# A change to a kernel

A Trainium2 kernel in raw Bass. Each change is traced through the code before it is run; then its result is given, and at the end why.

## The inputs

The reference program's inputs, by name, type and shape:

~~~text
L0_attn_x: float32 [4, 512, 128]
L0_attn_w_qkv: float32 [384, 128]
L0_attn_b_qkv: float32 [384]
L0_attn_w_out: float32 [128, 128]
L0_attn_b_out: float32 [128]
L0_ffn_Wg: float32 [128, 8]
L0_ffn_W1: float32 [8, 128, 256]
L0_ffn_b1: float32 [8, 256]
L0_ffn_W2: float32 [8, 256, 128]
L0_ffn_b2: float32 [8, 128]
L0_c: float32 [4, 128]
L0_wmod: float32 [128, 768]
L1_attn_Wq: float32 [128, 128]
L1_attn_Wk: float32 [128, 128]
L1_attn_Wv: float32 [128, 128]
L1_attn_Wo: float32 [128, 128]
L1_attn_bo: float32 [128]
L1_attn_betas: float32 [1, 4, 1, 1]
L1_attn_mem: float32 [4, 32, 32]
L1_attn_z: float32 [4, 32, 1]
L1_ffn_Wqkv: float32 [6, 128, 3072]
L1_ffn_q_scale: float32 [6, 64]
L1_ffn_k_scale: float32 [6, 64]
L1_ffn_Wo: float32 [6, 1024, 128]
L1_ffn_ln_g: float32 [6, 128]
L1_ffn_ln_b: float32 [6, 128]
L1_ffn_W1: float32 [6, 128, 682]
L1_ffn_b1: float32 [6, 682]
L1_ffn_W2: float32 [6, 341, 128]
L1_ffn_b2: float32 [6, 128]
L1_c: float32 [4, 128]
L1_wmod: float32 [128, 768]
~~~

## The kernel

This version passes the check below. Parts that the changes do not touch are left out, as marked.

~~~python
import math
from contextlib import ExitStack
import numpy as np
import concourse.bass as bass
from concourse import mybir
F32 = mybir.dt.float32
F32R = mybir.dt.float32r
BF16 = mybir.dt.bfloat16
ALU = mybir.AluOpType
ACT = mybir.ActivationFunctionType
AX = mybir.AxisListType
P = 128
B = 4
S = 512
# ... lines 15 to 20 left out
DEPTH, HL, DL, WIN = 6, 16, 64, 32
INNER = HL * DL
PAIRS = HL // 2
DI = int(P * 4 * 2 / 3)
CH = [(0, P), (P, P), (2 * P, DI - 2 * P)]
FFC = len(CH)
# ... lines 27 to 31 left out
def shape_constants():
# ... lines 33 to 44 left out
    half = np.arange(0, DL, 2, dtype=f)
# ... lines 46 to 63 left out
class Chain:
    def __init__(self, eng, sem, base=0):
        self.eng, self.sem, self.base, self.n = eng, sem, base, 0
# ... lines 67 to 69 left out
    def mark(self, ins):
        ins.then_inc(self.sem, 1)
# ... lines 72 to 75 left out
NMAX = 2 * H0 * T
# ... lines 77 to 80 left out
def build(nc, ins, out):
    ctx = ExitStack()
    with ctx:
        def sb(name, shape, dt=F32):
            return ctx.enter_context(nc.sbuf_tensor(name, shape, dt))
        def here():
            return (nc.sbuf_base + 31) // 32 * 32
        def sem(name):
            return ctx.enter_context(nc.semaphore(name))
        ident = sb("ident", [P, P])
        biases_at = here()
# ... lines 92 to 112 left out
        wqkv_at = here()
        QstB = nc.alloc_sbuf_tensor_at("QstB", [P, G, S], F32R, offset=wqkv_at)
        KstB = nc.alloc_sbuf_tensor_at("KstB", [P, G, S], F32R, offset=wqkv_at + 4 * G * S)
        wqkv = sb("wqkv", [P, 3, INNER])
        w_lo = nc.alloc_sbuf_tensor_at("w_lo", [P, 3, INNER], F32R, offset=wqkv_at)
        w_hi = (sb("wq_hi", [P, INNER], F32R), sb("wk_hi", [P, INNER], F32R),
                nc.alloc_sbuf_tensor_at("wv_hi", [P, INNER], F32R, offset=biases_at))
        assert here() >= wqkv_at + 8 * G * S
# ... lines 121 to 127 stand in the diff
        lcol = sb("lcol", [P, DEPTH, 9])
        rtab = sb("rtab", [P, 4, T, DL])
# ... lines 130 to 138 stand in the diff
        mv = sb("mv", [P, T, 2])
        rstd = sb("rstd", [P, T])
        xs_hi = sb("xs_hi", [P, S], F32R)
        tmp = xcur[:, 1, :]
        slab_at = here()
        slab = sb("slab", [P, (2 * G + 2) * S])
        Qst = nc.alloc_sbuf_tensor_at("Qst", [P, G, S], F32R, offset=slab_at)
# ... lines 146 to 151 stand in the diff
                self.at = 0
            def take(self, *shape, part=P):
                n = int(np.prod(shape))
                v = arena[0:part, self.at:self.at + n]
                self.at += n
                assert self.at <= ARENA, self.at
                if len(shape) == 2:
                    v = v.rearrange("p (a b) -> p a b", b=shape[1])
                if len(shape) == 3:
                    v = v.rearrange("p (a b c) -> p a b c", b=shape[1], c=shape[2])
                return v
# ... lines 163 to 170 left out
        pt_at = a.at
# ... lines 172 to 183 left out
        setup.at = pt_at
# ... lines 185 to 211 left out
        xsF, hB = xcur[:, 0, :], hT[:, 0, :]
# ... lines 213 to 223 left out
        Ex = a.take(HL, 2 * WIN)
        mx = a.take(HL)
        sm = a.take(HL)
# ... lines 227 to 233 stand in the diff
        fin = rb.rearrange("p k n -> p (k n)").rearrange("p (b s) -> p b s", b=B)
        fout = ra.rearrange("p r k n -> p (r k n)")[:, 0:B * S].rearrange("p (b s) -> p b s", b=B)
        pj = ctx.enter_context(nc.psum_tensor("pj", [P, 2, S], F32))
# ... lines 237 to 247 left out
        ld_q, ld_k, ld_v, ld_wo, ld_ff = sem("ld_q"), sem("ld_k"), sem("ld_v"), sem("ld_wo"), sem("ld_ff")
# ... lines 249 to 280 left out
        qk_tr, qk_cp, sc_mm, t_sub, e_exp, ri_ok = (
            sem("qk_tr"), sem("qk_cp"), sem("sc_mm"), sem("t_sub"), sem("e_exp"), sem("ri_ok"))
        e_tr, on_ok, on_tr = sem("e_tr"), sem("on_ok"), sem("on_tr")
# ... lines 284 to 289 stand in the diff
            sem("lnb_in"), sem("lnb_var"), sem("lnb_rstd"), sem("lnb_norm"), sem("lnb_back"), sem("lnb_out"))
        masked, tab_ok = sem("masked"), sem("tab_ok")
        x_fin, f_tr, f_cp = sem("x_fin"), sem("f_tr"), sem("f_cp")
# ... lines 293 to 296 left out
        LNB = (lnb_in, lnb_var, lnb_rstd, lnb_norm, lnb_back, lnb_out, lnb_bn, lnb_ag)
# ... lines 298 to 312 left out
        def wait(eng, s_, v_):
            if v_ > 0:
                eng.wait_ge(s_, v_)
        block = ctx.enter_context(nc.Block())
        N_CONST = []
        NB = DEPTH * B
        NTILE = NB * T
        def LC(m, k, w=P):
            return lcol[0:w, m // B, k:k + 1]
        class Slot:
            def __init__(self, l, b, t):
# ... lines 324 to 327 left out
                self.later = 0 < l < DEPTH
# ... lines 329 to 345 left out
        TA, TZ, MY, MZ = NTILE - 2, NTILE - 1, NB - 2, NB - 1
# ... lines 347 to 351 left out
        def _(sp):
            def load(dst, src, late=0):
                sp.dma_start(dst, src, allow_slow_non_contiguous=True).then_inc((ld_const, ld_mid, ld_late)[late], 16)
                N_CONST.append(late)
            x_v = ins["L0_attn_x"].rearrange("b (t p) k -> b p t k", p=P)
            def load_x(b):
                sp.dma_start(rows(b), x_v[b]).then_inc(ld_x[b], 16)
# ... lines 359 to 368 left out
            sp.wait_ge(zeroed, 1)
            for j in range(2):
                for c in range(3):
                    load(bst[c * GW:(c + 1) * GW, 0, j, :],
                         ins["L0_attn_b_qkv"][j * P:(j + 1) * P].rearrange("(g r) -> r g", g=G), 1)
            load(bv[:, :], ins["L0_attn_b_qkv"][2 * P:3 * P].partition_broadcast(P), 1)
            load(bout[:, 0:1], ins["L0_attn_b_out"].unsqueeze(1), 1)
            load(bout[:, 1:2], ins["L1_attn_bo"].unsqueeze(1), 1)
            load(hm[:, :], ins["hm"], 1)
            load(alibi, ins["alibi"], 1)
            for b in range(1, B):
                load_x(b)
            load(wg[:, :], ins["L0_ffn_Wg"], 2)
            load(mw1, ins["L0_ffn_W1"].rearrange("e k h -> k e h"), 2)
            load(mw2, ins["L0_ffn_W2"].rearrange("e (c k) n -> k e c n", c=2), 2)
            for c in range(2):
                load(mb1[:, :, c], ins["L0_ffn_b1"][:, c * P:(c + 1) * P].rearrange("e k -> k e"), 2)
            load(mb2[:, :], ins["L0_ffn_b2"], 2)
            load(rev[:, :, :], ins["rev"], 2)
            load(causal, ins["causal"], 2)
            sp.wait_ge(zeroed, 3)
            for h in range(H1):
                load(memz[h * D1:(h + 1) * D1, h * D1:(h + 1) * D1], ins["L1_attn_mem"][h], 2)
                load(memz[h * D1:(h + 1) * D1, P + h:P + h + 1], ins["L1_attn_z"][h], 2)
            load(wmask[:, :, :], ins["wmask"], 2)
            load(rot[:, :, :, :], ins["rot"], 2)
            load(qks[:, 0, 0:DEPTH, :], ins["L1_ffn_q_scale"].partition_broadcast(P), 2)
            load(qks[:, 1, 0:DEPTH, :], ins["L1_ffn_k_scale"].partition_broadcast(P), 2)
            for k, n in enumerate(("L1_ffn_ln_g", "L1_ffn_ln_b", "L1_ffn_b2")):
                load(lcol[:, :, k], ins[n].rearrange("l k -> k l"), 2)
            for k, (o, n) in enumerate(CH):
                for part_ in range(2):
                    load(lcol[0:n, :, 3 + 3 * part_ + k],
                         ins["L1_ffn_b1"][:, part_ * DI + o:part_ * DI + o + n].rearrange("l k -> k l"), 2)
            w_v = ins["L1_ffn_Wo"].rearrange("l (p k) n -> l k p n", k=P)
            def qkv_weights(l, k):
                wait(sp, pj_mm, (l * (T * B) - 1) * 6 + 2 + 2 * k)
                sp.dma_start(wqkv[:, k, :],
                             ins["L1_ffn_Wqkv"][l:l + 1, :, k * INNER:(k + 1) * INNER]
                             .rearrange("a k n -> (a k) n")).then_inc(LD_W[k], 16)
            def wo_weights(l):
# ... lines 410 to 419 stand in the diff
                                 ).then_inc(ld_ff, 16)
            def windows(g, t):
                sp.wait_ge(v_cp, g * 2 + 2)
                wait(sp, o_mm, g - 1)
                for u in range(2):
                    f = slice(u * S, (u + 1) * S)
                    for w in range(1, G):
                        sp.dma_start(V2[u * DL:(u + 1) * DL, t % 2, w, :],
                                     Vt[(w - 1) * WIN:(w + 1) * WIN, t, f]).then_inc(v2_in[t % 2], 16)
                    sp.dma_start(V2[u * DL + WIN:(u + 1) * DL, t % 2, 0, :], Vt[0:WIN, t, f]
                                 ).then_inc(v2_in[t % 2], 16)
                    if t > 0:
                        sp.dma_start(V2[u * DL:u * DL + WIN, t % 2, 0, :], Vt[P - WIN:P, t - 1, f]
                                     ).then_inc(v2_in[t % 2], 16)
            def slot(s_):
                l, b, t, g = s_.l, s_.b, s_.t, s_.g
                if s_.later and b == 0 and t == 0:
                    qkv_weights(l, 2)
                layer_end = s_.ahead is not None and b == B - 1 and t == T - 1
                if layer_end:
                    qkv_weights(l + 1, 0)
                if s_.later and b == 0 and t == 2:
# ... lines 442 to 447 stand in the diff
                    ff_weights(l)
            def gate_spread(b):
                sp.wait_ge(s_ev, b + 1)
                sp.dma_start(gate_mem[b], sT[0:NE, :]).then_inc(gate_out, 16)
                if b == 0:
                    sp.wait_ge(pv_done, B * H0 // 4)
                if b >= 2:
                    sp.wait_ge(m_sc, (b - 1) * NE)
                sp.wait_ge(gate_out, b * 16 + 16)
                for n in range(TURNED, NE):
                    sp.dma_start(gate_rows[:, b % 2, n - TURNED, :], gate_mem[b, n].partition_broadcast(P)
# ... lines 459 to 461 left out
            sp.wait_ge(scores, B * H0 * T + 3 * H1 * T)
            for k in range(3):
                sp.dma_start(wqkv[:, k, :], ins["L1_ffn_Wqkv"][0, :, k * INNER:(k + 1) * INNER]
# ... lines 465 to 470 stand in the diff
            windows(TZ, T - 1)
            out_v = out.rearrange("b (t p) k -> b p t k", p=P)
            for b in range(B):
                sp.wait_ge(f_cp, b + 1)
                sp.dma_start(out_v[b], fout[:, b, :].rearrange("p (t k) -> p t k", k=P)).then_inc(st_out, 16)
            sp.wait_ge(st_out, 16 * B)
# ... lines 477 to 482 left out
        def _(pe):
            def mm(o, l, r, start=True, stop=True, **k):
                return nc.tensor.matmul(o, l, r, start=start, stop=stop, **k)
# ... lines 486 to 521 left out
            def stack(k, b, i, bank):
                mm(bank, wst[:, k, i % 2, i // 2, :], H(b)).then_inc(st_mm, 1)
# ... lines 524 to 535 left out
            def mem_query(b, bank):
                mm(bank, wT[:, 4, :], H(b)).then_inc(qk_mm, 1)
# ... lines 538 to 551 left out
            def out_project(k, b, bank):
                pe.wait_ge(of_ev, k * B + b + 1)
                mm(bank, wT[:, 4 * k + 3, :], OS[b % 2]).then_inc(prj, 1)
# ... lines 555 to 622 left out
            def first_layer(h):
# ... lines 624 to 626 left out
                if b < B - 1:
# ... lines 628 to 639 left out
                    for f, i in enumerate(FILL.get(r, ())):
                        if f == 0:
                            pe.wait_ge(st_lo, made(0, b + 1) + i)
                        else:
                            wait(pe, o_tok, h // 4 - 1)
# ... lines 645 to 670 left out
            def up(j):
                b, n = divmod(j, NE)
                for c in range(2):
                    if j >= 1:
                        pe.wait_ge(m_relu, j * 2 - 1 + c)
                    mm(pj[:, c], mw1[:, n, c * P:(c + 1) * P], H(b)).then_inc(m_h, 1)
# ... lines 677 to 834 left out
            def project(g, t, c):
                if c < 2:
                    wait(pe, v_cp, g * 2 - 1 + c)
# ... lines 838 to 843 left out
                mm(pj[:, c % 2], xs_lo[:, x_], w_hi[k][:, w_], start=False).then_inc(pj_mm, 1)
# ... lines 845 to 868 left out
            def window_scores(g, t, i):
# ... lines 870 to 872 left out
                for pr in range(4 * i, 4 * i + 4):
                    for u in range(2):
                        d = slice(u * DL, (u + 1) * DL)
                        for w in range(G):
                            last = mm(sc[w * WIN:(w + 1) * WIN, u, pr * 2 * WIN:(pr + 1) * 2 * WIN],
# ... lines 878 to 882 left out
            def values(n, g, t, i):
# ... lines 884 to 886 left out
                wait(pe, on_ok, g)
                for pr in range(4 * i, 4 * i + 4):
                    for u in range(2):
                        d = slice(u * DL, (u + 1) * DL)
                        for w in range(G):
                            q = slice(w * WIN, (w + 1) * WIN)
                            last = mm(oo[q, u, pr * DL:(pr + 1) * DL], PT[d, pr, q],
                                      V2[d, t % 2, w, pr * DL:(pr + 1) * DL], skip_group_check=True)
# ... lines 895 to 903 stand in the diff
                n2, t2 = (n, t - 2) if t >= 2 else (n - 1, t + 2)
                weighted_ = min(g - 2, NTILE)
# ... lines 906 to 929 left out
                def values_(i):
                    if i == 0 and s_.mw is not None:
                        pe.wait_ge(y_att, s_.mw * T + s_.iw + 1)
                    if i == 0 and t == 0 and m2 is not None:
                        pe.wait_ge(lnb_out, m2 + 1)
                    if i == 0 and t >= 1 and m2 is not None:
                        pe.wait_ge(ff_ev, m2 * FFC + t)
# ... lines 937 to 943 left out
                def wo_quarter(m, i):
                    pe.wait_ge(o_cp, (m * T + i + 1) * 2)
                    tok = slice(i * P, (i + 1) * P)
                    for p_ in range(PAIRS):
                        last = mm(oo[:, 1, tok], wo[:, p_, :], oT[:, p_, tok], start=(p_ == 0),
                                  stop=(p_ == PAIRS - 1))
# ... lines 950 to 955 stand in the diff
                    last.then_inc(w2_mm, 1)
                if b == 0 and t == 0:
                    pe.wait_ge(wl_ok[0], l + 1)
                queries(0)
                if s_.mw is not None:
                    if b == 0 and t == 3:
                        pe.wait_ge(ld_wo, l * 16 + 16)
                    if t >= 1 and m2 is not None:
                        pe.wait_ge(gelu_ev, m2 * FFC + t)
                    wait(pe, on_ok, g - 2)
                    wo_quarter(s_.mw, s_.iw)
                if t == 3 and m1 is not None:
                    pe.wait_ge(t_sub, g - 1)
                    pe.wait_ge(xs_f, m1 + 1)
# ... lines 970 to 975 left out
                if t == 3 and m2 is not None:
                    ff_down(m2)
# ... lines 978 to 1000 left out
                    window_scores(g - 1, (t - 1) % T, 0)
                if d_:
# ... lines 1003 to 1009 stand in the diff
                    pe.wait_ge(on_ok, g - 1)
                    norm_back(LNB, LNB_BANKS[1], m1)
# ... lines 1012 to 1021 left out
            def last_out_project(lo, hi):
                tok = slice(lo * P, hi * P)
                for p_ in range(PAIRS):
                    last = mm(oo[:, 0 if lo == 1 else 1, tok], wo[:, p_, :], oT[:, p_, tok], start=(p_ == 0),
                              stop=(p_ == PAIRS - 1))
                last.then_inc(wo_mm, 1)
            def last_down(m):
                for k, (o, w) in enumerate(CH):
                    pe.wait_ge(ff_ev, m * FFC + k + 1)
                    last = mm(LAST_DOWN[m], w2[0:w, k, :], fa[0:w, k, :], start=(k == 0), stop=(k == FFC - 1))
# ... lines 1032 to 1038 stand in the diff
                    pe.wait_ge(qk_cp, TZ * 4 + j + 1)
                    turn_probs(TA, j)
                values(NB - 1, TA, T - 2, 0)
# ... lines 1042 to 1058 left out
                ff_up(MY, 1, LAST_FF[MY][1])
# ... lines 1060 to 1064 left out
                pe.wait_ge(ff_ev, MY * FFC + 1)
                ff_up(MY, 2, LAST_FF[MY][2])
                pe.wait_ge(xs_f, MZ + 1)
# ... lines 1068 to 1074 stand in the diff
                last_down(MZ)
                final(B - 1)
            run_slots(slot)
            drain()
        @block.vector
        def _(ve):
            v = nc.vector
            def ln_stats(sems, bank, k, entered):
                if entered is not None:
# ... lines 1084 to 1091 left out
            def ln_apply(sems, bank, k):
                ve.wait_ge(sems[2], k + 1)
                for t in range(T):
                    last = v.tensor_scalar(xn[:, t, :], bank[:, t * P:(t + 1) * P], mv[:, t, 0:1],
                                           rstd[:, t:t + 1], ALU.subtract, ALU.mult)
# ... lines 1097 to 1117 left out
            v.tensor_tensor(cw[:, 2], cw[:, 0], cT[:, :, :], ALU.mult).then_inc(silu_d, 1)
# ... lines 1119 to 1157 left out
            def low(k, b, i, bank):
# ... lines 1159 to 1162 left out
                v.scalar_tensor_tensor(out=dst, in0=bank[q], scalar=bst[q, k, j, g_:g_ + 1],
                                       in1=dst, op0=ALU.add, op1=ALU.subtract).then_inc(st_lo, 1)
# ... lines 1165 to 1182 left out
            def elu_sum(b):
                ve.wait_ge(elu_e, b + 1)
                v.scalar_tensor_tensor(out=sqT, in0=qTs, scalar=0.0, in1=eq_, op0=ALU.max,
                                       op1=ALU.add).then_inc(elu_s, 1)
# ... lines 1187 to 1202 left out
            def mix(b):
# ... lines 1204 to 1210 left out
                v.tensor_tensor(o_, o_, AM(b), ALU.add).then_inc(mixed, 1)
            def add_out(k, b, bank):
# ... lines 1213 to 1216 left out
                v.tensor_tensor(X(b), X(b), tmp[:, :], ALU.add).then_inc(x_add, 1)
# ... lines 1218 to 1233 left out
            def heads(k, h0, h1, first, each):
                nh, hb, sbs, gb = places(k)
                bias = (alibi, causal)[k]
# ... lines 1237 to 1299 left out
            def route_in(b, bank):
# ... lines 1301 to 1303 left out
                v.tensor_tensor(R[0], lg, wide(0), ALU.subtract).then_inc(lg_sub, 1)
# ... lines 1305 to 1322 left out
            def route_out(b):
# ... lines 1324 to 1327 left out
                v.tensor_tensor(R[11 + b % 2], R[10], wide(5), ALU.mult).then_inc(routed, 1)
            def add_experts(b):
                ve.wait_ge(m_y, (b + 1) * NE)
                ch.do(v.tensor_scalar(tmp[:, :], oo[:, 0], modT[:, b, GB:GB + 1], None, ALU.mult))
                v.tensor_tensor(X(b), X(b), tmp[:, :], ALU.add).then_inc(x_add, 1)
            def experts():
                for j in range(NE * B):
# ... lines 1335 to 1350 left out
                    v.tensor_tensor(hsc[:, j % 2], hes[:, j % 2], gate.unsqueeze(1).broadcast_to([P, 2, S]),
                                    ALU.mult).then_inc(m_sc, 1)
# ... lines 1353 to 1454 left out
            def rotate(g, t, c):
                k, hf = c // 2, c % 2
                wait(ve, sum_ok, g * 2 + k - 1)
# ... lines 1458 to 1463 left out
                v.tensor_tensor(ra[:, t % 2, k, co].rearrange("p (h u d) -> p h u d", u=2, d=DL // 2), src,
                                tc_.unsqueeze(1).broadcast_to(wide), ALU.mult)
                v.tensor_tensor(rb[:, k, co].rearrange("p (h u d) -> p h u d", u=2, d=DL // 2),
                                src[:, :, ::-1, :], ts_.unsqueeze(1).broadcast_to(wide), ALU.mult
                                ).then_inc(rot_ev, 1)
            def lengths(g, c):
                k, hf = c // 2, c % 2
                v.tensor_reduce(ss[:, k, hf * PAIRS:(hf + 1) * PAIRS, 0],
                                sq[:, c % 2].rearrange("p (h d) -> p h d", d=DL), AX.X, ALU.add
                                ).then_inc(ss_ok, 1)
            def clamp(g, k):
                ve.wait_ge(ss_ok, g * 4 + 2 * k + 2)
                wait(ve, qk_rdy, g * 2 - 2 + k + 1)
                v.tensor_reduce(rr[:, k, :], ss[:, k, :, :], AX.X, ALU.max).then_inc(r_ok, 1)
            def soft1(g):
# ... lines 1479 to 1482 left out
                v.tensor_tensor(Tm.rearrange("p (a u) b -> p u a b", u=2),
                                sc[:, :, :].rearrange("p u (a b) -> p u a b", b=2 * WIN),
                                mx.rearrange("p (u a) -> p u a", u=2).unsqueeze(3)
                                .broadcast_to([P, 2, PAIRS, 2 * WIN]), ALU.subtract).then_inc(t_sub, 1)
            def row_sums(g):
                ve.wait_ge(e_exp, g + 1)
                v.tensor_reduce(sm, Ex, AX.X, ALU.add).then_inc(sm_ok, 1)
# ... lines 1490 to 1492 left out
            def weighted(g):
                ve.wait_ge(ri_ok, g + 1)
                wait(ve, on_tr, g * 2)
                ve.wait_ge(o_mm, g + 1)
                v.tensor_tensor(On.rearrange("p (a u d) -> p u a d", u=2, d=DL),
                                oo[:, :, :].rearrange("p u (a d) -> p u a d", d=DL),
                                ri.rearrange("p (a u) -> p u a", u=2).unsqueeze(3)
                                .broadcast_to([P, 2, PAIRS, DL]), ALU.mult).then_inc(on_ok, 1)
            def weights_low(l, k):
                ve.wait_ge(wh_ok[k], l + 1)
                v.tensor_tensor(w_lo[:, k, :], wqkv[:, k, :], w_hi[k][:, :], ALU.subtract).then_inc(wl_ok[k], 1)
            def ff_gate(m, k, bank):
# ... lines 1505 to 1511 stand in the diff
                def add_attention():
                    part = YT[:, s_.yw:s_.yw + P]
                    ve.wait_ge(wo_mm, s_.mw * T + s_.iw + 1)
                    v.tensor_tensor(part, oo[:, 1, s_.iw * P:(s_.iw + 1) * P], part, ALU.add).then_inc(y_att, 1)
                if b == 0 and t == 0:
                    ve.wait_ge(tab_ok, l * 2 + 1)
                wait(ve, qk_tr, (g - 2) * 4 + 2)
                if t >= 1 and m2 is not None:
                    ff_gate(m2, t - 1, oo)
                rotate(g, t, 0)
                if t == 3 and m1 is not None:
                    ln_stats(LNB, LNB_BANKS[0], m1, m1)
                if s_.mw is not None:
# ... lines 1525 to 1535 left out
                if t == 3 and m1 is not None:
                    ln_apply(LNB, LNB_BANKS[0], m1)
                if t == 3 and m2 is not None:
                    y = YT[:, s_.y2:s_.y2 + S]
                    ve.wait_ge(w2_mm, m2 + 1)
                    v.scalar_tensor_tensor(out=y, in0=sc[:, 0], scalar=LC(m2, 2), in1=y,
                                           op0=ALU.add, op1=ALU.add).then_inc(y_ff, 1)
                if b == 0 and t == 0:
                    ve.wait_ge(tab_ok, l * 2 + 2)
                wait(ve, qk_tr, (g - 2) * 4 + 4)
# ... lines 1546 to 1563 left out
            def final_sum(b):
# ... lines 1565 to 1567 left out
                v.scalar_tensor_tensor(out=fin[:, b, :], in0=YT[:, b * S:(b + 1) * S],
                                       scalar=modT[:, b, 6 + GB:7 + GB], in1=XT[:, b * S:(b + 1) * S],
                                       op0=ALU.mult, op1=ALU.add).then_inc(x_fin, 1)
# ... lines 1571 to 1573 left out
            def last_attention(lo, hi):
                b = (B - 1) * S
                part = YT[:, b + lo * P:b + hi * P]
                ve.wait_ge(wo_mm, MZ * T + lo + 1)
                v.tensor_tensor(part, oo[:, 0 if lo == 1 else 1, lo * P:hi * P], part, ALU.add).then_inc(y_att, 1)
            def last_sum(m):
                b = m % B * S
                ve.wait_ge(w2_mm, m + 1)
                v.scalar_tensor_tensor(out=YT[:, b:b + S], in0=LAST_DOWN[m], scalar=LC(m, 2),
                                       in1=YT[:, b:b + S], op0=ALU.add, op1=ALU.add).then_inc(y_ff, 1)
# ... lines 1584 to 1613 left out
        def _(ac):
            def act(o, i, f, **k):
                return nc.scalar.activation(o, i, f, **k)
# ... lines 1617 to 1623 left out
            def ln_finish(sems, bank, k, scale, bias, dst):
                ac.wait_ge(sems[4], k + 1)
                act(dst, bank, ACT.Identity, scale=scale, bias=bias).then_inc(sems[5], 1)
# ... lines 1627 to 1639 left out
            def mem_query(b, bank):
                ac.wait_ge(qk_mm, b + 1)
                act(qTs, bank, ACT.Copy).then_inc(qk_ev, 1)
# ... lines 1643 to 1645 left out
            def out_copy(k, b, bank):
                ac.wait_ge(of_tr, k * B + b + 1)
                act(OS[b % 2], bank, ACT.Copy).then_inc(of_ev, 1)
            def group_out(k, g):
# ... lines 1650 to 1653 left out
                act(OTs, oo[:, 0], ACT.Copy).then_inc(o_copied, 1)
            def heads(k, h0, h1, each):
                nh, hb, sbs, gb = places(k)
                for h in range(h0, h1 + 1):
                    for i in range(T):
# ... lines 1659 to 1670 left out
                        if h < h1:
# ... lines 1672 to 1675 left out
                            act(Pr[:, n % 4, 0:w], Ssb[:, n % 4, 0:w], ACT.Exp, scale=-1.0,
                                bias=nmax[:, n % NMAX:n % NMAX + 1], **kept).then_inc(probs, 1)
# ... lines 1678 to 1769 left out
            def weights_high(l, k):
                ac.wait_ge(LD_W[k], l * 16 + 16)
                act(w_hi[k][:, :], wqkv[:, k, :], ACT.Copy).then_inc(wh_ok[k], 1)
# ... lines 1773 to 1780 left out
            def table(g, l, k):
                ac.wait_ge(tabs, l + 1)
                wait(ac, rot_ev, g * 4 - 2 + 2 * k)
                act(rtab[:, 2 * k:2 * k + 2], rnext[:, 2 * k:2 * k + 2], ACT.Copy).then_inc(tab_ok, 1)
# ... lines 1785 to 1787 left out
            def copy_v(g, t, c):
                ac.wait_ge(pj_mm, g * 6 + c + 5)
                act(Vt[:, t, :].rearrange("p (u a d) -> p a u d", u=2, d=DL)[:, 4 * c:4 * c + 4],
                    pj[:, c].rearrange("p (a u d) -> p a u d", u=2, d=DL), ACT.Copy).then_inc(v_cp, 1)
# ... lines 1792 to 1796 left out
            def take_qk_part(g, t, j):
                ac.wait_ge(qk_tr, g * 4 + j + 1)
                src = tr[:, j % 2].rearrange("p (a b) -> p a b", b=DL)
                at = j % 2 * DL
                dst = qT[:, :, at:at + DL] if j < 2 else kT[:, :, WIN + t * P + at:WIN + t * P + at + DL]
                act(dst, src, ACT.Copy).then_inc(qk_cp, 1)
            def mask(g, t):
                wait(ac, t_sub, g)
                act(sc[:, :, :].rearrange("p u (a b) -> p (u a) b", b=2 * WIN),
                    wmask[:, 1 if t == 0 else 0, :].unsqueeze(1).broadcast_to([P, HL, 2 * WIN]), ACT.Copy
                    ).then_inc(masked, 1)
            def take_probs(g, j):
                ac.wait_ge(e_tr, g * 2 + j + 1)
                if j == 0:
                    wait(ac, o_mm, g)
                act(PT[:, 4 * j:4 * j + 4, :], tr[:, j].rearrange("p (a b) -> p a b", b=P), ACT.Copy
                    ).then_inc(pt_cp, 1)
            def take_out(g, t, j):
# ... lines 1815 to 1824 stand in the diff
                g2, t2 = g - 2, (t - 2) % T
                layer_end = s_.ahead is not None and b == B - 1 and t == T - 1
                wait(ac, ss_ok, g * 4 - 1)
# ... lines 1828 to 1830 left out
                if s_.later and b == 0 and t == 0:
                    weights_high(l, 1)
                    table(g, l, 1)
                if d_:
                    ac.wait_ge(t_sub, g - 1)
                    wait(ac, e_tr, g2 * 2)
                    wait(ac, sm_ok, g2)
# ... lines 1838 to 1840 left out
                wait(ac, ss_ok, g * 4)
# ... lines 1842 to 1850 left out
                if s_.later and b == 0 and t == 0:
# ... lines 1852 to 1860 left out
                if c_ and t == 3:
                    if m2 is not None:
                        ac.wait_ge(y_ff, m2 + 2)
                    if m1 is not None:
                        ac.wait_ge(lnb_norm, m1 + 1)
# ... lines 1866 to 1872 left out
                if s_.ahead is not None and t == 1:
# ... lines 1874 to 1876 left out
                    shifted(xs_hi, YT[:, s_.ahead:s_.ahead + S], 0, P).then_inc(xs_h, 1)
                if t == 2 and m1 is not None:
                    ac.wait_ge(y_att, m1 * T + T)
# ... lines 1880 to 1885 stand in the diff
                wait(ac, o_mm, g - T + 2)
                copy_v(g, t, 0)
                if t < 3 and m2 is not None:
                    function_tables(GELU_SET)
                if d_:
                    wait(ac, wo_mm, (g2 // T - 1) * T + t2 + 1)
                    take_out(g2, t2, 0)
                    take_out(g2, t2, 1)
                if t < 3 and m2 is not None:
                    gelu(m2, t, oo)
# ... lines 1896 to 1901 stand in the diff
                    take_qk_part(g, t, 0)
                    take_qk_part(g, t, 1)
            def drain():
# ... lines 1905 to 1916 left out
                ac.wait_ge(wo_mm, MY * T + T)
# ... lines 1918 to 1922 left out
                gelu(MY, 0, LAST_FF[MY][0])
                gelu(MY, 1, LAST_FF[MY][1])
                for j in range(2):
                    take_out(TZ, T - 1, j)
                ac.wait_ge(y_att, MZ * T + 3)
# ... lines 1928 to 1934 stand in the diff
        @block.gpsimd
        def _(gp):
            p_ = nc.gpsimd
            ch = Chain(gp, pool_c)
            p_.memset(bst[:, :, :, :], 0.0).then_inc(zeroed, 1)
            p_.memset(memz[:, :], 0.0).then_inc(zeroed, 1)
            p_.memset(lcol[:, :, :], 0.0).then_inc(zeroed, 1)
            ch.do(p_.memset(half_neg[:, :], -0.5))
            def power(sems, k):
                gp.wait_ge(sems[7], k + 1)
                p_.tensor_scalar(rstd[:, :], mv[:, :, 1], 1.0, EPS, ALU.mult, ALU.add).then_inc(sems[1], 1)
                gp.wait_ge(sems[1], k + 1)
                p_.tensor_tensor(rstd[:, :], rstd[:, :], half_neg[:, 0:T], ALU.pow).then_inc(sems[2], 1)
            def mask_heads():
                for h in range(B * H0):
# ... lines 1950 to 1955 left out
                    gp.wait_ge(st_lo, made(0, b) + 2 * g_ + 1)
                    if h >= 2:
                        gp.wait_ge(scores, (h - 1) * T)
                    p_.tensor_scalar(Qm[:, h % 2, :], QS[b % 2][:, g_, :], hm[:, hl % (H0 // G):hl % (H0 // G) + 1],
                                     1.0, ALU.mult, ALU.mult).then_inc(q_masked, 1)
            power(LNA, 0)
            gp.wait_ge(ld_mid, n_mid)
            mask_heads()
            for area in (xs_hi[:, 0:1].bitcast(F32), xs_lo[:, 0:1].bitcast(F32), xsF[:, 0:1],
                         qks[:, :, DEPTH, :]):
                p_.memset(area, 0.0).then_inc(zeroed, 1)
            for i in range(NORM_AT["B", B - 1], len(NORMS) - 2):
                power(LNA, i)
            gp.wait_ge(scores, B * (H0 + H1) * T)
            p_.memset(V2, 0.0).then_inc(zeroed, 1)
            def add_parts(g, t, k):
                gp.wait_ge(rot_ev, g * 4 + 2 * k + 2)
                r_ = ra[:, t % 2, k, :]
                p_.tensor_tensor(r_, r_, rb[:, k, :], ALU.add).then_inc(sum_ok, 1)
            def newton(g, k):
                gp.wait_ge(pow_ok, g * 2 + k + 1)
                p_.tensor_tensor(rl[:, k, :], rs[:, k, :], rs[:, k, :], ALU.mult).then_inc(newt, 1)
                gp.wait_ge(newt, g * 8 + 4 * k + 1)
                p_.tensor_tensor(rl[:, k, :], rl[:, k, :], rr[:, k, :], ALU.mult).then_inc(newt, 1)
                gp.wait_ge(newt, g * 8 + 4 * k + 2)
                p_.tensor_scalar(rl[:, k, :], rl[:, k, :], -0.5, 1.5, ALU.mult, ALU.add).then_inc(newt, 1)
                gp.wait_ge(newt, g * 8 + 4 * k + 3)
                p_.tensor_tensor(rs[:, k, :], rs[:, k, :], rl[:, k, :], ALU.mult).then_inc(newt, 1)
            def scaled(g, t, k):
                gp.wait_ge(sum_ok, g * 2 + k + 1)
                gp.wait_ge(newt, g * 8 + 4 * k + 4)
                r3 = ra[:, t % 2, k, :].rearrange("p (h d) -> p h d", d=DL)
                p_.tensor_tensor(r3, r3, rs[:, k, :].unsqueeze(2).broadcast_to([P, HL, DL]), ALU.mult
                                 ).then_inc(qk_rdy, 1)
            def low_half(k, y, lo, hi):
                gp.wait_ge(xs_h, k)
                hp = P // 2
                p_.tensor_tensor(xs_lo[0:hp, lo:hi], y[0:hp, lo:hi], xs_hi[0:hp, lo:hi], ALU.subtract
                                 ).then_inc(xs_m, 1)
                gp.wait_ge(xs_m, k)
                a_ = max(lo, 1)
                p_.tensor_tensor(xs_lo[hp:P, a_:hi], y[hp:P, a_ - 1:hi - 1], xs_hi[hp:P, a_:hi], ALU.subtract
                                 ).then_inc(xs_l, 1)
                gp.wait_ge(xs_l, k)
# ... lines 2000 to 2005 stand in the diff
                    qv = qks[:, k, l:l + 1, :]
                    p_.tensor_tensor(rnext[:, 2 * k], rot[:, 2 * k], qv.broadcast_to([P, T, DL]), ALU.mult)
                    for u in range(2):
                        h_ = slice(u * DL // 2, (u + 1) * DL // 2)
                        o_ = slice((1 - u) * DL // 2, (2 - u) * DL // 2)
                        last = p_.tensor_tensor(rnext[:, 2 * k + 1, :, h_], rot[:, 2 * k + 1, :, h_],
                                                qks[:, k, l:l + 1, o_].broadcast_to([P, T, DL // 2]), ALU.mult)
                last.then_inc(tabs, 1)
            def slot(s_):
                l, b, t, n, g = s_.l, s_.b, s_.t, s_.n, s_.g
                if t == 3 and s_.m1 is not None:
                    power(LNB, s_.m1)
# ... lines 2018 to 2023 stand in the diff
                if t == 0:
                    low_half(n * 2 + 2, YT[:, s_.y0:s_.y0 + S], P, S)
                if s_.ahead is not None and t == 1:
# ... lines 2027 to 2029 left out
                if s_.ahead is not None and b == B - 1 and t == T - 1:
                    weights_low(l + 1, 0)
# ... lines 2032 to 2037 stand in the diff
                    weights_low(l + 1, 1)
            weights_low(0, 0)
            weights_low(0, 1)
            gp.wait_ge(wl_ok[0], 1)
            low_half(1, YT[:, 0:S], 0, P)
            gp.wait_ge(pv_done, B // 2 * 10)
            p_.memset(kT[:, :, 0:WIN], 0.0).then_inc(zeroed, 1)
            p_.memset(ss[:, :, :, 1], 1e-24).then_inc(zeroed, 1)
            run_slots(slot)
# ... lines 2047 to 2052 stand in the diff
        'L1_ffn_Wqkv', 'L1_ffn_q_scale', 'L1_ffn_k_scale', 'L1_ffn_Wo', 'L1_ffn_ln_g', 'L1_ffn_ln_b',
        'L1_ffn_W1', 'L1_ffn_b1', 'L1_ffn_W2', 'L1_ffn_b2', 'L1_c', 'L1_wmod']
def kernel(**inputs):
# ... lines 2056 to 2067 left out
~~~

## The check

Each version is built for the chip and then run in the instruction-level simulator with its race detector on. The run must end, and the outputs must be finite and agree with the reference within bounds. A version can fail by a data race, a semaphore race, a deadlock, NaN or inf, wrong values, a read of memory that it has not written, or a refusal by the build. The simulator fills memory that was never written with NaN and refuses most reads of bytes that still belong to an earlier tile.

## Change 1, to the kernel above

~~~diff
--- before.py
+++ after.py
@@ -121,7 +121,9 @@
         wo_at = here()
         VhB = nc.alloc_sbuf_tensor_at("VhB", [P, T, H0, PADH], F32, offset=wo_at)
         wo = sb("wo", [P, PAIRS, P])
+        w1_at = here()
         w1 = sb("w1", [P, 2 * DI])
+        w1_lo = nc.alloc_sbuf_tensor_at("w1_lo", [P, 2 * DI], F32R, offset=w1_at)
         w2 = sb("w2", [P, FFC, P])
         assert here() >= wo_at + 4 * T * H0 * PADH
         qks = sb("qks", [P, 2, DEPTH + 1, DL])
@@ -130,9 +132,12 @@
         rnext = wT[:, :, :].rearrange("p (k a) (b d) -> p k (a b) d", k=4, b=2)
         XT = sb("XT", [P, B * S])
         YT = sb("YT", [P, B * S])
+        xcur_at = here()
         xcur = sb("xcur", [P, 2, S])
+        hB_hi = nc.alloc_sbuf_tensor_at("hB_hi", [P, S], F32R, offset=xcur_at + 4 * S)
         hT_at = here()
         hT = sb("hT", [P, 2, S])
+        hB_lo = nc.alloc_sbuf_tensor_at("hB_lo", [P, S], F32R, offset=hT_at)
         xs_lo = nc.alloc_sbuf_tensor_at("xs_lo", [P, S], F32R, offset=hT_at + 4 * S)
         xn = sb("xn", [P, T, P])
         stats = sb("stats", [P, T, 6])
@@ -146,6 +151,7 @@
         Kst = nc.alloc_sbuf_tensor_at("Kst", [P, G, S], F32R, offset=slab_at + 4 * G * S)
         Qm = nc.alloc_sbuf_tensor_at("Qm", [P, 2, S], F32R, offset=slab_at + 8 * G * S)
         ARENA = 27504
+        arena_at = here()
         arena = sb("arena", [P, ARENA])
         class Area:
             def __init__(self):
@@ -227,7 +233,9 @@
         ri = a.take(HL)
         PT = a.take(PAIRS, P)
         oT = a.take(PAIRS, S)
-        ge = a.take(FFC, S)
+        ge = a.take(2, S)
+        w1_hi = nc.alloc_sbuf_tensor_at("w1_hi", [P, 2 * DI], F32R, offset=arena_at + 4 * a.at)
+        a.take(2 * DI)
         fa = a.take(FFC, S)
         V2 = slab[:, 0:G * INNER].rearrange("p (b w f) -> p b w f", b=2, w=G)
         On = slab[:, G * INNER:(G + 1) * INNER]
@@ -284,6 +292,7 @@
         v2_in = (sem("v2_even"), sem("v2_odd"))
         pt_cp, o_mm, o_cp, wo_mm, y_att, xs_f = (
             sem("pt_cp"), sem("o_mm"), sem("o_cp"), sem("wo_mm"), sem("y_att"), sem("xs_f"))
+        ld_w1, w1_h, w1_l, hb_h, hb_l = sem("ld_w1"), sem("w1_h"), sem("w1_l"), sem("hb_h"), sem("hb_l")
         w1_mm, gelu_ev, ff_ev, w2_mm, y_ff = (
             sem("w1_mm"), sem("gelu_ev"), sem("ff_ev"), sem("w2_mm"), sem("y_ff"))
         lnb_in, lnb_var, lnb_rstd, lnb_norm, lnb_back, lnb_out = (
@@ -410,10 +419,12 @@
                 wait(sp, wo_mm, l * (T * B))
                 sp.dma_start(wo[:, :, :], w_v[l:l + 1].rearrange("a k p n -> (a k) p n")
                              ).then_inc(ld_wo, 16)
+            def up_weights(l):
+                wait(sp, w1_mm, l * B * FFC)
+                sp.dma_start(w1[:, :], ins["L1_ffn_W1"][l:l + 1].rearrange("a k n -> (a k) n")
+                             ).then_inc(ld_w1, 16)
             def ff_weights(l):
                 wait(sp, w2_mm, l * B)
-                sp.dma_start(w1[:, :], ins["L1_ffn_W1"][l:l + 1].rearrange("a k n -> (a k) n")
-                             ).then_inc(ld_ff, 16)
                 for k, (o, n) in enumerate(CH):
                     sp.dma_start(w2[0:n, k, :],
                                  ins["L1_ffn_W2"][l:l + 1, o:o + n, :].rearrange("a k n -> (a k) n")
@@ -442,6 +453,8 @@
                     wo_weights(l)
                 if layer_end:
                     qkv_weights(l + 1, 1)
+                if s_.later and b == 1 and t == 3:
+                    up_weights(l)
                 if s_.c_:
                     windows(g - 1, (t - 1) % T)
                 if s_.later and b == 1 and t == 3:
@@ -465,6 +478,7 @@
                              ).then_inc(LD_W[k], 16)
             sp.wait_ge(pv_done, B // 2 * 10)
             wo_weights(0)
+            up_weights(0)
             ff_weights(0)
             sp.wait_ge(zeroed, 8)
             run_slots(slot)
@@ -895,9 +909,14 @@
                 if i == 1:
                     last.then_inc(o_mm, 1)
             def ff_up(m, k, bank):
-                o, w = CH[k]
-                mm(bank[0:w, 1], w1[:, DI + o:DI + o + w], hB)
-                mm(bank[0:w, 0], w1[:, o:o + w], hB).then_inc(w1_mm, 1)
+                w = CH[k][1]
+                for half, o in ((1, DI + CH[k][0]), (0, CH[k][0])):
+                    mm(bank[0:w, half], w1_hi[:, o:o + w], hB_hi[:, :], stop=False)
+                    mm(bank[0:w, half], w1_lo[:, o:o + w], hB_hi[:, :], start=False, stop=False)
+                    if half:
+                        pe.wait_ge(hb_l, m + 1)
+                    last = mm(bank[0:w, half], w1_hi[:, o:o + w], hB_lo[:, :], start=False)
+                last.then_inc(w1_mm, 1)
             def slot(s_):
                 l, b, t, n, g = s_.l, s_.b, s_.t, s_.n, s_.g
                 new, c_, d_, m1, m2 = s_.new, s_.c_, s_.d_, s_.m1, s_.m2
@@ -950,6 +969,8 @@
                     last.then_inc(wo_mm, 1)
                 def ff_down(m):
                     pe.wait_ge(ff_ev, m * FFC + 3)
+                    if b == 2:
+                        pe.wait_ge(ld_ff, s_.l2 * 48 + 48)
                     pe.wait_ge(t_sub, g - 1)
                     for k, (o, w) in enumerate(CH):
                         last = mm(sc[:, 0], w2[0:w, k, :], fa[0:w, k, :], start=(k == 0), stop=(k == FFC - 1))
@@ -1003,7 +1024,9 @@
                     out_()
                 if t < 3 and m2 is not None:
                     if b == 2 and t == 0:
-                        pe.wait_ge(ld_ff, s_.l2 * 64 + 64)
+                        pe.wait_ge(w1_l, s_.l2 + 1)
+                    if t == 0:
+                        pe.wait_ge(hb_h, m2 + 1)
                     pe.wait_ge(on_ok, g - 1)
                     ff_up(m2, t, oo)
                 if t == 3 and m1 is not None:
@@ -1032,7 +1055,7 @@
                 last.then_inc(w2_mm, 1)
             def drain():
                 pe.wait_ge(v_cp, TZ * 2 + 2)
-                pe.wait_ge(lnb_out, MY + 1)
+                pe.wait_ge(hb_h, MY + 1)
                 ff_up(MY, 0, LAST_FF[MY][0])
                 pe.wait_ge(e_exp, TA + 1)
                 for j in range(2):
@@ -1068,7 +1091,7 @@
                 norm_in(LNB, LAST_NORM[0], xsF)
                 last_down(MY)
                 norm_back(LNB, LAST_NORM[1], MZ)
-                pe.wait_ge(lnb_out, MZ + 1)
+                pe.wait_ge(hb_h, MZ + 1)
                 for k in range(FFC):
                     ff_up(MZ, k, LAST_FF[MZ][k])
                 final(2)
@@ -1505,7 +1528,7 @@
                 w = CH[k][1]
                 ve.wait_ge(gelu_ev, m * FFC + k + 1)
                 v.scalar_tensor_tensor(out=fa[0:w, k, :], in0=bank[0:w, 0], scalar=LC(m, 3 + k, w),
-                                       in1=ge[0:w, k, :], op0=ALU.add, op1=ALU.mult).then_inc(ff_ev, 1)
+                                       in1=ge[0:w, k % 2, :], op0=ALU.add, op1=ALU.mult).then_inc(ff_ev, 1)
             def slot(s_):
                 l, b, t, n, g = s_.l, s_.b, s_.t, s_.n, s_.g
                 new, c_, d_, m1, m2 = s_.new, s_.c_, s_.d_, s_.m1, s_.m2
@@ -1815,10 +1838,16 @@
                 ac.wait_ge(on_tr, g * 2 + j + 1)
                 act(oT[:, :, t * P + j * DL:t * P + (j + 1) * DL], tr[:, j].rearrange("p (a b) -> p a b", b=DL),
                     ACT.Copy).then_inc(o_cp, 1)
+            def up_high(l):
+                ac.wait_ge(ld_w1, l * 16 + 16)
+                act(w1_hi[:, :], w1[:, :], ACT.Copy).then_inc(w1_h, 1)
+            def hidden_high(m):
+                ac.wait_ge(lnb_out, m + 1)
+                act(hB_hi[:, :], hB, ACT.Copy).then_inc(hb_h, 1)
             def gelu(m, k, bank):
                 w = CH[k][1]
                 ac.wait_ge(w1_mm, m * FFC + k + 1)
-                act(ge[0:w, k, :], bank[0:w, 1], ACT.Gelu, bias=LC(m, 6 + k, w)).then_inc(gelu_ev, 1)
+                act(ge[0:w, k % 2, :], bank[0:w, 1], ACT.Gelu, bias=LC(m, 6 + k, w)).then_inc(gelu_ev, 1)
             def slot(s_):
                 l, b, t, n, g = s_.l, s_.b, s_.t, s_.n, s_.g
                 new, c_, d_, m1, m2 = s_.new, s_.c_, s_.d_, s_.m1, s_.m2
@@ -1880,6 +1909,8 @@
                     shifted(xsF, YT[:, s_.y1:s_.y1 + S], 0, S).then_inc(xs_f, 1)
                 if layer_end:
                     weights_high(l + 1, 0)
+                if b == 1 and t == 3:
+                    up_high(l)
                 if t == 0:
                     wait(ac, pj_mm, n * (6 * T))
                     shifted(xs_hi, YT[:, s_.y0:s_.y0 + S], P, S).then_inc(xs_h, 1)
@@ -1896,6 +1927,7 @@
                     function_tables(LOG_EXP)
                 if t == 3 and m1 is not None:
                     ln_finish(LNB, LNB_BANKS[1], m1, LC(m1, 0), LC(m1, 1), hB)
+                    hidden_high(m1)
                 if t == T - 1:
                     inverse_root(g, 1)
                 if c_:
@@ -1928,7 +1960,10 @@
                 shifted(xsF, YT[:, (B - 1) * S:B * S], 0, S).then_inc(xs_f, 1)
                 gelu(MY, 2, LAST_FF[MY][2])
                 ln_finish(LNB, LAST_NORM[1], MZ, LC(MZ, 0), LC(MZ, 1), hB)
+                hidden_high(MZ)
                 for k in range(FFC):
+                    if k == 2:
+                        ac.wait_ge(ff_ev, MZ * FFC + 1)
                     gelu(MZ, k, LAST_FF[MZ][k])
             run_slots(slot)
             drain()
@@ -2000,6 +2035,12 @@
             def weights_low(l, k):
                 gp.wait_ge(wh_ok[k], l + 1)
                 p_.tensor_tensor(w_lo[:, k, :], wqkv[:, k, :], w_hi[k][:, :], ALU.subtract).then_inc(wl_ok[k], 1)
+            def up_low(l):
+                gp.wait_ge(w1_h, l + 1)
+                p_.tensor_tensor(w1_lo[:, :], w1[:, :], w1_hi[:, :], ALU.subtract).then_inc(w1_l, 1)
+            def hidden_low(m):
+                gp.wait_ge(hb_h, m + 1)
+                p_.tensor_tensor(hB_lo[:, :], hB, hB_hi[:, :], ALU.subtract).then_inc(hb_l, 1)
             def tables(l):
                 wait(gp, tab_ok, l * 2)
                 for k in range(2):
@@ -2018,6 +2059,8 @@
                 if g > 0:
                     newton(g - 1, 1)
                     scaled(g - 1, (t - 1) % T, 1)
+                if t == 0 and s_.m2 is not None:
+                    hidden_low(s_.m2)
                 add_parts(g, t, 0)
                 newton(g, 0)
                 scaled(g, t, 0)
@@ -2032,6 +2075,8 @@
                 if g == 1:
                     power(LNA, NORM_AT["D", 3])
                 add_parts(g, t, 1)
+                if b == 1 and t == 3:
+                    up_low(l)
                 if g == 0:
                     power(LNA, NORM_AT["D", 2])
                 if s_.ahead is not None and b == B - 1 and t == T - 1:
@@ -2047,6 +2092,7 @@
             newton(TZ, 1)
             scaled(TZ, T - 1, 1)
             power(LNB, MZ)
+            hidden_low(MZ)
 _INS = ['L0_attn_x', 'L0_attn_w_qkv', 'L0_attn_b_qkv', 'L0_attn_w_out', 'L0_attn_b_out', 'L0_ffn_Wg',
         'L0_ffn_W1', 'L0_ffn_b1', 'L0_ffn_W2', 'L0_ffn_b2', 'L0_c', 'L0_wmod', 'L1_attn_Wq', 'L1_attn_Wk',
         'L1_attn_Wv', 'L1_attn_Wo', 'L1_attn_bo', 'L1_attn_betas', 'L1_attn_mem', 'L1_attn_z',
~~~

### Trace

1. The diff, in order.
- SBUF: `w1_lo` (F32R) is laid over `w1`. `hB_hi` sits at `xcur_at + 4 * S`, which is `xcur[:, 1]`, the bytes of `tmp`. `hB_lo` sits at `hT_at`, the bytes of `hB`.
- Arena: `ge` shrinks from 3 to 2 tiles; `w1_hi` takes 2*DI = 682 words.
- Semaphores `ld_w1, w1_h, w1_l, hb_h, hb_l` are new.
- SP: `up_weights(l)` splits the `w1` load from `ff_weights`, so `ld_ff` steps by 48 per layer. It is called at b=1, t=3 of later layers, and once at the start.
- PE: `ff_up` runs three F32R products per half and waits on `hb_l`; `ff_down` waits on `ld_ff`; the up step waits on `w1_l` and `hb_h`; the drain waits on `hb_h` in place of `lnb_out`.
- VectorE: `ff_gate` reads `ge[k % 2]`.
- ScalarE: `up_high`, `hidden_high`, `gelu` into `ge[k % 2]`, and a drain wait on `ff_ev`.
- Pool: `up_low`, `hidden_low(s_.m2)` at t=0, `up_low` at b=1, t=3, and `hidden_low(MZ)` in the drain.

2. Aliases. `hB` is `hT[:, 0, :]`, so `hidden_low` subtracts in place, element on element, with input and output the same address. `xs_lo` starts at `hT_at + 4*S` and is not touched. `hB_hi` lies on `tmp`, which the printed code writes in `add_experts` and `add_out`, both before the first `lnb_norm` in VectorE's program. The first `hidden_high` waits for `lnb_out`, which stands behind VectorE's `lnb_norm` through PE and ScalarE. The `tmp` uses close there.

3. Arena size. The old `ge` was 1536 words. The new `ge` plus `w1_hi` is 1024 + 682 = 1706, which is 170 words more. `take` asserts against 27504, but the earlier takes are left out, so the total cannot be formed.

4. Operand legality. The output of a Pool `tensor_tensor` in F32R is the form of `w_lo`. The new matmuls have both operands in F32R, outputs of at most 128 partitions and 512 columns in one PSUM bank each. The last chunk has 341 - 256 = 85 columns and, for the second half, starts at column 597. The Trainium skill does not say that F32R needs an even count; the start is a multiple of 4 bytes. In each half the first product has the default start and the next two `start=False`, with the halves in separate banks, so the accumulation flags are sound.

5. Weights of the up step. `up_weights(l)` waits for `w1_mm` = 12l. The drain handles MY = 22 and MZ = 23, while the slots run `ff_up(m2, t)`. Slot block n=23 finishes the norm of `m1` = 22, and m2 is one block later again, so m1 = n-1 and m2 = n-2. At layer l, b=1 (n = 4l+1), m2 = 4l-1, and its third up step at t=2 brings `w1_mm` to 12l. SP's wait at t=3 can be met. ScalarE then waits for `ld_w1` = 16l+16 and writes `w1_hi`; Pool waits for `w1_h` = l+1 and writes `w1_lo`; PE at b=2, t=0 waits for `w1_l` = l+1, with m2 = 4l. The layer-0 load comes from the `up_weights(0)` call. This chain closes.

6. `w2`. It is three DMAs per layer, 48. `ff_down(m2)` at b=2, t=3 waits for `l2*48 + 48`, the full count. Down steps at b=3 and later follow it on PE. Closed.

7. `ge` with two slots. Can `gelu(m, 2)` overwrite `ge[0]` before `ff_gate(m, 0)` read it? At t=2 PE's `values_` waits for `ff_ev` = m2*3+2 before the up step whose `w1_mm` releases that gelu. In the drain PE has `pe.wait_ge(ff_ev, MY * FFC + 1)` before `ff_up(MY, 2)`. For MZ, ScalarE's new wait does it. `gelu(m+1, 0)` follows `ff_gate(m, 2)` through the wait for `ff_ev` = 3m+3 in `ff_down`, or in `last_down` in the drain. Closed.

8. Reuse of `hB`, `hB_hi`, `hB_lo` in slots. ScalarE rewrites `hB` for m1 at t=3. Before that, at t=2, it ran `gelu(m2, 2)`, which waited for `w1_mm` = 3*m2+3, an increment on the last matmul reading them; the skill's tensor page has matmuls complete in program order. `hidden_high` waits for `lnb_out`, and Pool's `hidden_low` waits for `hb_h`. Closed.

9. Counts of `hb_h`. First trip: n=1, t=3, m1=0 gives 1. Last slot: n=23, t=3, m1=22 gives 23. The drain's `hidden_high(MZ)` gives 24. PE's `pe.wait_ge(hb_h, MY + 1)` needs 23, which the slots supply.

10. Counts of `hb_l`. The only increment is in `hidden_low`. Pool calls it in slots at `if t == 0 and s_.m2 is not None: hidden_low(s_.m2)`, under the same condition as PE's `ff_up(m2, 0, oo)`.
- First: n=2, m2=0, `hb_l` = 1; PE waits for 1.
- Middle: n=12, m2=10, value 11; PE waits for 11.
- Last: n=23, m2=21, value 22; PE waits for 22.
After the slots the value is 22.

11. Who supplies m = MY = 22? Could a slot have m2 = 22 at t=0? Then PE would run `ff_up(22, 0)` in the slot, although the drain runs `ff_up(MY, 0..2)` and ScalarE's drain `gelu(MY, 0..2)`. The `w1_mm` numbering m*3+k+1 gives each m only three increments, so no slot has it. Pool's program after `run_slots(slot)` is `newton(TZ, 1)`, `scaled(TZ, T - 1, 1)`, `power(LNB, MZ)`, `hidden_low(MZ)`; there is no `hidden_low(MY)`. The left-out lines of Pool's slot are unchanged and cannot call a new function.

12. PE in the drain: `ff_up(MY, 0, ...)` runs the first two products of the gate half (`half` = 1), then `pe.wait_ge(hb_l, m + 1)` with m = 22, so it needs 23. The value is 22. The one remaining increment is in `hidden_low(MZ)`, which waits for `hb_h` >= 24. That comes from ScalarE's `hidden_high(MZ)`, placed after `gelu(MY, 0)`. That gelu waits for `w1_mm` >= 22*3 + 1 = 67, raised only by the end of this same `ff_up(MY, 0)`. Pool waits on ScalarE, ScalarE on PE, PE on Pool. Pool's `power(LNB, MZ)` also depends on later drain work of PE. The cycle does not depend on timing.

13. Weighing. The hand-over of `w1`, `ge`, `hB_hi` and `w2` closes in the slots, and no race appears ahead of the drain. The unseen arena total and any builder limit on odd F32R widths leave a small chance of refusal. The certain fault is the missing low half for batch MY, so the forecast is that all slots complete and the run stops in the drain with PE waiting for `hb_l` = 23.

Verdict before the run: it deadlocks (chance of passing: 3 in 100).

### Result

The version deadlocked.

~~~text
DeadlockException: Deadlock detected!
simulate(): machine quiescent with 23 timeline(s) still parked — deadlock:
  core 0 I-1346: parked on SemWait { wait: SyncWait { sync_type: semaphore, id: 231, ant_name: Some("f_cp"), wait_mode: sem_ge_imm, wait_value: Some(1), wait_reg: None }, receive_overhead_ns: 0 }
  core 0 I-28753: parked on SemWait { wait: SyncWait { sync_type: semaphore, id: 215, ant_name: Some("hb_l"), wait_mode: sem_ge_imm, wait_value: Some(23), wait_reg: None }, receive_overhead_ns: 29 }
  core 0 I-36180: parked on SemWait { wait: SyncWait { sync_type: semaphore, id: 206, ant_name: Some("o_mm"), wait_mode: sem_ge_imm, wait_value: Some(95), wait_reg: None }, receive_overhead_ns: 7 }
[cut]
~~~

## Trying a fix

Steps 11 and 12 found this: `hb_l` at 23 parks PE in `ff_up(MY, 0, ...)`; `f_cp` and `o_mm` are downstream. A repair must supply `hidden_low(MY)` before `power(LNB, MZ)`; placing it ahead of `newton(TZ, 1)` adds no dependence on drain work.

~~~diff
--- before.py
+++ after.py
@@ -2090,4 +2090,5 @@
             p_.memset(ss[:, :, :, 1], 1e-24).then_inc(zeroed, 1)
             run_slots(slot)
+            hidden_low(MY)
             newton(TZ, 1)
             scaled(TZ, T - 1, 1)
~~~

ScalarE raises `hb_h` to 23 in the last slot, before `inverse_root(g, 1)`, so Pool can subtract and raise `hb_l` to 23; `hidden_low(MZ)` then makes 24. ScalarE rewrites `hB` only after `gelu(MY, 2)`, whose `w1_mm` count follows the last matmul that reads the low half. No space is added. The remaining risk is a race or wrong value in the drain, hidden so far, perhaps over a left-out use of `tmp`. Chance of passing: 88 in 100.

The patched version passed the check.

The run bears out the cure: with the low half of batch `MY` made, the version ends and meets the value and race bounds; it was not run on a chip. The feared drain race did not show. That `f_cp` is downstream rests on left-out lines of the final stage, so it is likely rather than shown. No part of the change is given up, and the printed code shows no further place to mend.

## Why change 1 failed

The rule comes from the code: every waited count needs an increment that does not depend on that wait. Before the change, PE's drain waited for `lnb_out`, which ScalarE had already raised for `MY` in the slots, and Pool had no part in the hand-over. A chip would hang too (not run); the Trainium skill's page on debugging hangs lists unsatisfiable semaphore waits as a cause.

The trace in hindsight. The forecast before the first run was right, and steps 10 to 12 decided it. Step 5's batch numbering (m1 = n-1, m2 = n-2) and step 2's ordering of the `tmp` uses were inferred with deciding lines left out. Step 2 also counts `add_out` among the printed writes of `tmp`, but the one printed line there that names `tmp` only reads it. Step 3 left the arena total open, and steps 4 and 13 left open a builder limit on F32R widths. The build of this version and the pass of the patched version settle both for the check. The pass also supports the closures in steps 5 to 9 there, while nothing is settled about the chip.

To carry over. When a change adds a per-batch producer step with its own semaphore to a software-pipelined loop, count its calls in the drain as well as in the slots. Every batch whose consumer moves into the drain needs its own producer call, placed so that it does not wait on work behind that consumer.
